# A change to a kernel

A Trainium2 kernel in raw Bass. Each change is traced through the code before it is run; then its result is given, and at the end why.

## The inputs

From the reference program:

~~~python
kernel_name = 'mk_cond_resid_d2_seqx_r8_f5f0dd'
_drawn_inputs = setup_inputs
def setup_inputs(seed: int=0):
    np.random.seed(seed)
    _w = jnp.asarray
    def _rec_inputs():
        import jax
        import jax.numpy as jnp
        _rk = jax.random.key(seed)
        x = -7.109e-05 + 0.9999 * jax.random.normal(jax.random.fold_in(_rk, 1), (64, 32, 512), jnp.float32)
        _lenS = 32 - jax.random.randint(jax.random.fold_in(_rk, 7), (64,), 0, max(1, 32 // 4) + 1, jnp.int32)
        _lenS2 = 32 - jax.random.randint(jax.random.fold_in(_rk, 8), (64,), 0, max(1, 32 // 4) + 1, jnp.int32)
        itok_B_0_15 = jax.random.randint(jax.random.fold_in(_rk, 11), (64,), 0, 16, jnp.int32)
        itok_B_0_2 = jax.random.randint(jax.random.fold_in(_rk, 12), (64,), 0, 3, jnp.int32)
        return (x, itok_B_0_15, itok_B_0_2)
    x, itok_B_0_15, itok_B_0_2 = _rec_inputs()
    def _L0_cond_setup():
        import jax, jax.numpy as jnp
        import numpy as np
        NUM_CONDITIONS = 16
        IN_CH = 32
        OUT_CH = 32
        B = 64
        T = 512
        key = jax.random.key(seed)
        k_x, k_w, k_c = jax.random.split(key, 3)
        x = jax.random.normal(k_x, (B, IN_CH, T), dtype=jnp.float32)
        bound = float(np.sqrt(6.0 / IN_CH))
        weights = jax.random.uniform(k_w, (NUM_CONDITIONS, IN_CH, OUT_CH), dtype=jnp.float32, minval=-bound, maxval=bound)
        condition = jax.random.randint(k_c, (B,), 0, NUM_CONDITIONS, dtype=jnp.int64)
        return {'x': x, 'weights': weights, 'condition': condition}
    _L0_cond_all = _L0_cond_setup()
    _L0_cond_in = {k: v for k, v in _L0_cond_all.items() if k in ('weights',)}
    del _L0_cond_all
    def _L1_cond_setup():
        import jax, jax.numpy as jnp
        import numpy as np
        B, S, D_IN, D_OUT = (4, 256, 512, 512)
        R, NUM_LABELERS = (32, 5)
        LORA_SCALING = 16 / 32
        key = jax.random.key(seed)
        k1, k2, k3, k4, k5 = jax.random.split(key, 5)
        x = jax.random.normal(k1, (B, S, D_IN), dtype=jnp.float32)
        labeler_index = jax.random.randint(k2, (B,), 0, NUM_LABELERS, dtype=jnp.int64)
        W = jax.random.normal(k3, (D_OUT, D_IN), dtype=jnp.float32) * 0.02
        lora_A = jax.random.normal(k4, (NUM_LABELERS, D_IN, R), dtype=jnp.float32) * 0.02
        lora_B_w = jax.random.normal(k5, (D_OUT, R), dtype=jnp.float32) * 0.02
        return {'x': x, 'labeler_index': labeler_index, 'W': W, 'lora_A': lora_A, 'lora_B_w': lora_B_w}
    _L1_cond_all = _L1_cond_setup()
    _L1_cond_in = {k: v for k, v in _L1_cond_all.items() if k in ('W', 'lora_A', 'lora_B_w')}
    del _L1_cond_all
    return {'x': x, 'itok_B_0_15': itok_B_0_15, 'itok_B_0_2': itok_B_0_2, 'L0_cond_weights': _L0_cond_in['weights'], 'L1_cond_W': _L1_cond_in['W'], 'L1_cond_lora_A': _L1_cond_in['lora_A'], 'L1_cond_lora_B_w': _L1_cond_in['lora_B_w']}
def setup_inputs(seed=0):
    import zlib
    import numpy as np
    out = dict(_drawn_inputs(seed))
    spreads = {}
    factors = {}
    for name, (base, spread) in spreads.items():
        noise = np.random.default_rng([zlib.crc32(name.encode()), seed]).standard_normal(out[name].shape)
        drawn = base * np.exp(spread * noise) if base else spread * noise
        out[name] = jnp.asarray(drawn.astype(out[name].dtype))
    for name, factor in factors.items():
        out[name] = (out[name] * factor).astype(out[name].dtype)
    return out
~~~

## The kernel

This version passes the check below. Lines that stand in the diff are not repeated here, as marked.

~~~python
from contextlib import ExitStack
import concourse.bass as bass
from concourse import mybir
F32 = mybir.dt.float32
F32R = mybir.dt.float32r
I32 = mybir.dt.int32
ALU = mybir.AluOpType
COPY = mybir.ActivationFunctionType.Copy
P = 128
def conditioned_lora_kernel(nc, x, cond, label, W0, W, A, Bw, out):
    B, S, T = x.shape
    NL, _, R = A.shape
    O = W.shape[0]
    BT = P // S
    TILES = B // BT
    PAIRS = TILES // 2
    C = T // P
    OC = O // P
    Q = P // R
    ROWS = 2 * P
# ... lines 21 to 35 stand in the diff
            return ctx.enter_context(nc.sbuf_tensor(name, shape, dt))
        def ps(name, shape):
            return ctx.enter_context(nc.psum_tensor(name, shape, F32))
        def sem(name):
            return ctx.enter_context(nc.semaphore(name))
        warm = sb("warm", [P, P], F32R)
        ident = sb("ident", [P, P])
# ... lines 43 to 49 stand in the diff
        ids_i = sb("ids_i", [1, 2, B], I32)
        ids_r = sb("ids_r", [1, 2, B], F32R)
        ones_r = sb("ones_r", [1, P], F32R)
        ids_all = sb("ids_all", [P, 2, B])
        w0_row = sb("w0_row", [P, TILES], I32)
        keep = sb("keep", [P, B])
        w_sb = sb("w_sb", [P, OC, T])
        a_sb = sb("a_sb", [P, NL, C, R])
        bw_sb = sb("bw_sb", [P, OC, R])
        a_rep = sb("a_rep", [P, C, 2, 2, R], F32R)
        bw_rep = sb("bw_rep", [P, OC, 2, 2, R], F32R)
        a_stack = sb("a_stack", [P, T], F32R)
        b_stack = sb("b_stack", [P, O], F32R)
        a_diff = sb("a_diff", [P, C, Q, R])
        ad_hi = sb("ad_hi", [P, C, Q, R], F32R)
        ad_lo = sb("ad_lo", [P, C, Q, R], F32R)
        m_hi = sb("m_hi", [P, C, O], F32R)
        m_lo = sb("m_lo", [P, C, O], F32R)
        w0_sel = sb("w0_sel", [P, TILES, S])
        x_rows = sb("x_rows", [P, 2, T])
        x_sb = sb("x_sb", [P, 2, 2, BT, J])
# ... lines 71 to 91 stand in the diff
        s_a0_in = sem("s_a0_in")
        s_a_in = sem("s_a_in")
# ... lines 94 to 104 stand in the diff
        s_ids_sb = sem("s_ids_sb")
        s_keep = sem("s_keep")
        s_row_of = sem("s_row_of")
        s_w0_row = sem("s_w0_row")
        s_diag = sem("s_diag")
        s_diag_right = sem("s_diag_right")
        s_adiff = sem("s_adiff")
        s_adhi = sem("s_adhi")
        s_adlo = sem("s_adlo")
        s_rep = sem("s_rep")
        s_bT = sem("s_bT")
        s_aT = sem("s_aT")
        s_b_stack = sem("s_b_stack")
        s_a_stack = sem("s_a_stack")
        s_rows_t = sem("s_rows_t")
        s_m = sem("s_m")
        s_mhi = sem("s_mhi")
        s_mlo = sem("s_mlo")
# ... lines 123 to 131 stand in the diff
        s_keptlo = sem("s_keptlo")
# ... lines 133 to 143 stand in the diff
        @blk.sync
        def _(sp):
            def load(p, slot):
# ... lines 147 to 155 stand in the diff
                sp.dma_start(w_sb[:, o], W[P * o:P * (o + 1), :]).then_inc(s_w_in[o], 16)
            sp.dma_start(x_rows[:, 1], x_tile[1]).then_inc(s_rows_in[1], 16)
# ... lines 158 to 178 stand in the diff
                           allow_small_or_imprecise_dtypes=True).then_inc(s_pool, 1)
            pool.wait_ge(s_pool, 1)
            nc.gpsimd.memset(ident[:], 0.0).then_inc(s_pool, 1)
            pool.wait_ge(s_pool, 2)
            nc.gpsimd.affine_select(out=ident[:], in_=ident[:], compare_op=ALU.not_equal, fill=1.0, base=0,
                                    pattern=[[-1, P]], channel_multiplier=1).then_inc(s_pool, 1)
            pool.wait_ge(s_pool, 3)
            nc.gpsimd.memset(fold_id[:], 0.0).then_inc(s_pool, 1)
            for j in range(Q):
                pool.wait_ge(s_pool, 4 + j)
                nc.gpsimd.affine_select(out=fold_id[:], in_=fold_id[:], compare_op=ALU.not_equal, fill=1.0,
                                        base=-R * j, pattern=[[-1, R]], channel_multiplier=1).then_inc(s_pool, 1)
            pool.wait_ge(s_cond_in, 16)
            pool.wait_ge(s_label_in, 16)
            nc.gpsimd.tensor_copy(ids_r[:], ids_i[:]).then_inc(s_ids, 1)
            for o in W_ORDER[2:]:
                pool.wait_ge(s_w_in[o], 16)
                w_diag = w_sb[:, o, P * o:P * (o + 1)]
                nc.gpsimd.tensor_tensor(w_diag, w_diag, ident[:], ALU.add).then_inc(s_diag_right, 1)
            def gather(t):
# ... lines 199 to 205 stand in the diff
            cond_v = ids_all[:, 0].rearrange("p (k b) -> p b k", b=BT)
            pool.wait_ge(s_diag_right, 2)
            for j in range(BT):
                quad = slice(R * j, R * (j + 1))
                if j:
                    pool.wait_ge(s_w0_row, j)
                nc.gpsimd.tensor_scalar(w0_row[quad], cond_v[quad, j], float(S), row_of[quad, 0:1],
                                        ALU.mult, ALU.add).then_inc(s_w0_row, 1)
            pool.wait_ge(s_w0_row, BT)
            nc.gpsimd.tensor_scalar(keep[:], ids_all[:, 1], -1.0, group[:, 0:1], ALU.add,
                                    ALU.is_equal).then_inc(s_keep, 1)
            pool.wait_ge(s_keep, 1)
            pool.wait_ge(s_a0_in, 16)
            pool.wait_ge(s_a_in, 16)
            nc.gpsimd.tensor_tensor(a_diff[:], a_sb[:, 1:NL].rearrange("p l c r -> p c l r"),
                                    a_sb[:, 0].unsqueeze(2).broadcast_to([P, C, Q, R]),
                                    ALU.subtract).then_inc(s_adiff, 1)
            pool.wait_ge(s_adiff, 1)
# ... lines 224 to 236 stand in the diff
            act.dma_start(ids_i[:, 0], cond.unsqueeze(0)).then_inc(s_cond_in, 16)
            act.dma_start(ids_i[:, 1], label.unsqueeze(0)).then_inc(s_label_in, 16)
            def split_rows(u, bank):
                act.wait_ge(s_rows_t, u + 1)
                nc.scalar.activation(xt_hi[:, 0, :, P * u:P * (u + 1)],
                                     bank[:].rearrange("p (c r) -> p c r", c=C), COPY).then_inc(s_xhi, 1)
# ... lines 243 to 262 stand in the diff
            split_rows(1, p_fold)
            split_m(1, 0)
            split_m(1, 1)
            act.wait_ge(s_adiff, 1)
            nc.scalar.activation(ad_hi[:], a_diff[:], COPY).then_inc(s_adhi, 1)
            def hi_kept(p):
                act.wait_ge(s_kept, p + 1)
                nc.scalar.activation(kept_hi[:], kept[:], COPY).then_inc(s_kepthi, 1)
# ... lines 271 to 279 stand in the diff
            stack_low(0)
# ... lines 281 to 317 stand in the diff
                nc.vector.transpose(xt[:, u].rearrange("p c (b s) -> p c b s", s=S),
                                    x_sb[:, slot, u].rearrange("p b (i c) -> p c b i", c=C)).then_inc(s_xt, 1)
            def split_rows(u, bank):
                dve.wait_ge(s_xhi, u + 1)
                cols = slice(P * u, P * (u + 1))
                nc.vector.tensor_tensor(xt_lo[:, 0, :, cols], bank[:].rearrange("p (c r) -> p c r", c=C),
                                        xt_hi[:, 0, :, cols].bitcast(F32), ALU.subtract).then_inc(s_xlo, 1)
            def split_x(t, slot, u):
                dve.wait_ge(s_xhi, t + 1)
# ... lines 327 to 336 stand in the diff
                nc.vector.tensor_tensor(kept[:].rearrange("p (b s) -> p b s", s=S),
                                        p_low[:, 0:ROWS].rearrange("p (b s) -> p b s", s=S),
                                        labels, ALU.mult).then_inc(s_kept, 1)
            def split_low(p):
                dve.wait_ge(s_kepthi, p + 1)
                nc.vector.tensor_tensor(kept_lo[:], kept[:], kept_hi[:].bitcast(F32),
                                        ALU.subtract).then_inc(s_keptlo, 1)
# ... lines 344 to 354 stand in the diff
            nc.vector.tensor_copy(ones_r[:], warm[0:1, :].bitcast(F32)).then_inc(s_ids, 1)
            dve.wait_ge(s_bw_in, 16)
            bw_two = bw_sb[:].unsqueeze(2).broadcast_to([P, OC, 2, R])
            nc.vector.tensor_copy(bw_rep[:, :, 0], bw_two).then_inc(s_rep, 1)
            dve.wait_ge(s_rep, 1)
            nc.vector.tensor_tensor(bw_rep[:, :, 1], bw_two, bw_rep[:, :, 0].bitcast(F32),
                                    ALU.subtract).then_inc(s_rep, 1)
            dve.wait_ge(s_a0_in, 16)
            a_two = a_sb[:, 0].unsqueeze(2).broadcast_to([P, C, 2, R])
            nc.vector.tensor_copy(a_rep[:, :, :, 0], a_two).then_inc(s_rep, 1)
            dve.wait_ge(s_rep, 3)
            nc.vector.tensor_tensor(a_rep[:, :, :, 1], a_two, a_rep[:, :, :, 0].bitcast(F32),
                                    ALU.subtract).then_inc(s_rep, 1)
            def diag_w(k):
                o = W_ORDER[k]
                dve.wait_ge(s_w_in[o], 16)
                w_diag = w_sb[:, o, P * o:P * (o + 1)]
                nc.vector.tensor_tensor(w_diag, w_diag, ident[:], ALU.add).then_inc(s_diag, 1)
# ... lines 373 to 382 stand in the diff
            nc.vector.tensor_copy(ids_all[:].rearrange("p u b -> p (u b)"), p_fold[:, 0:2 * B]).then_inc(s_ids_sb, 1)
            split_rows(0, p_low)
# ... lines 385 to 409 stand in the diff
            split_x(2, 1, 0)
            split_x(3, 1, 1)
            dve.wait_ge(s_keep, 1)
            keep_low(0)
            split_low(0)
            dve.wait_ge(s_x_in[0], 16 * Q)
            transpose_x(0, 0)
            dve.wait_ge(s_keptlo, 1)
            keep_low(1)
# ... lines 419 to 460 stand in the diff
            def low_pair(slot, waits=False):
                for c in range(C):
                    mm(p_low[:, 0:ROWS], ad_hi[:, c], xt_hi[:, slot, c], start=(c == 0), stop=False)
                    mm(p_low[:, 0:ROWS], ad_hi[:, c], xt_lo[:, slot, c], start=False, stop=False)
                if waits:
                    pe.wait_ge(s_adlo, 1)
                for c in range(C):
                    last = mm(p_low[:, 0:ROWS], ad_lo[:, c], xt_hi[:, slot, c], start=False, stop=(c == C - 1))
                last.then_inc(s_low, 1)
            def main_tile(bank, slot, u, cols=slice(0, O), half=None):
                to = bank[:, cols]
                rows = slice(P * u, P * (u + 1))
                for c in range(C):
                    if half is not None:
                        pe.wait_ge(s_mlo, 2 * half + c // 2 + 1)
                    mm(to, xt_hi[:, slot, c, rows], m_hi[:, c, cols], start=(c == 0 and half != 1), stop=False)
                    mm(to, xt_hi[:, slot, c, rows], m_lo[:, c, cols], start=False, stop=False)
                    mm(to, xt_lo[:, slot, c, rows], m_hi[:, c, cols], start=False, stop=False)
            def fold_pair():
                mm(p_fold[:, 0:ROWS], fold_to[:, 0], kept_hi[:], start=True, stop=False)
                mm(p_fold[:, 0:ROWS], fold_to[:, 1], kept_lo[:], start=False, stop=True).then_inc(s_fold, 1)
# ... lines 482 to 503 stand in the diff
            def transpose_rows(u, bank):
                pe.wait_ge(s_rows_in[u], 16)
                rows_t = x_rows[:, u].rearrange("p (t c) -> p c t", c=C)
                for c in range(C):
                    last = mm(bank[:, P * c:P * (c + 1)], rows_t[:, c], ident[:], start=(c == 0), stop=(c == C - 1),
                              is_transpose=True)
                last.then_inc(s_rows_t, 1)
            pe.wait_ge(s_warm, 1)
            for i in range(WARM):
                mm(p_low[:], warm[:], warm[:].unsqueeze(1).broadcast_to([P, 4, P]), start=True, stop=True)
            def transpose_groups(bank, source):
                for c in range(C):
                    last = mm(bank[:, P * c:P * (c + 1)], source[:, c].bitcast(F32), ident[:], start=(c == 0),
                              stop=(c == C - 1), is_transpose=True)
                return last
            def spread_ids():
                pe.wait_ge(s_ids, 2)
                mm(p_fold[:, 0:2 * B], ones_r[:], ids_r[:].rearrange("p u b -> p (u b)"), start=True,
# ... lines 522 to 530 stand in the diff
            transpose_w(0)
            pe.wait_ge(s_diag, 2)
            transpose_w(1)
            pe.wait_ge(s_b_stack, 1)
            pe.wait_ge(s_a_stack, 1)
            lora_half(0)
            pe.wait_ge(s_diag_right, 1)
            transpose_w(2)
            pe.wait_ge(s_diag_right, 2)
            transpose_w(3)
            pe.wait_ge(s_ids_sb, 1)
# ... lines 542 to 604 stand in the diff
    import concourse.bacc as bacc
    from concourse.bass_utils import run_bass_kernel_spmd
    nc = bacc.Bacc("TRN2", target_bir_lowering=False, num_devices=1)
    arrays, args = {}, []
    for name in _INS:
        a = np.ascontiguousarray(inputs[name])
        arrays[f"in_{name}"] = a
        args.append(nc.dram_tensor(f"in_{name}", a.shape, mybir.dt.from_np(a.dtype), kind="ExternalInput").ap())
    shape = inputs["x"].shape
    out = nc.dram_tensor("out_0", shape, F32, kind="ExternalOutput").ap()
    conditioned_lora_kernel(nc, *args, out)
    r = run_bass_kernel_spmd(nc, [arrays], core_ids=[0])
    return r.results[0]["out_0"]
~~~

## The check

Each version is built for the chip and then run in the instruction-level simulator with its race detector on. The run must end, and the outputs must be finite and agree with the reference within bounds. A version can fail by a data race, a semaphore race, a deadlock, NaN or inf, wrong values, a read of memory that it has not written, or a refusal by the build. The simulator fills memory that was never written with NaN and refuses most reads of bytes that still belong to an earlier tile.

## Change 1, to the kernel above

~~~diff
--- before.py
+++ after.py
@@ -21,15 +21,15 @@
     WARM = 6
     H = O // 2
     W_ORDER = (1, 0, 3, 2)
-    LOOPS = PAIRS // 2 - 1
+    QUADS = PAIRS // 2
+    E = O // 4
     assert S == R == 32 and NL == Q + 1 and T == O == 512
     J = T // Q
     assert J == P and C == J // R and C == Q
     x_pair = x.rearrange("(k b) s (q j) -> k q s b j", b=2 * BT, q=Q)
     x_tile = x.rearrange("(k b) s t -> k (b s) t", b=BT)
     A_cols = A.rearrange("l (p c) r -> p l (c r)", c=C)
-    out_pair = out.rearrange("(k u b) s t -> k (b s) u t", u=2, b=BT)
-    out_tile = out.rearrange("(k b) s t -> k (b s) t", b=BT)
+    out_rows = out.rearrange("(k b) s t -> k s b t", b=BT)
     W0_rows = W0.rearrange("n c d -> (n c) d")
     with ExitStack() as ctx:
         def sb(name, shape, dt=F32):
@@ -43,7 +43,6 @@
         fold_id = sb("fold_id", [P, R])
         fold_parts = sb("fold_parts", [P, 2, 2, 2, R])
         fold_to = sb("fold_to", [P, 2, 2, 2, R], F32R)
-        block = sb("block", [P, BT])
         p_num = sb("p_num", [P, 1])
         group = sb("group", [P, 1])
         row_of = sb("row_of", [P, 1])
@@ -71,21 +70,20 @@
         xt = sb("xt", [P, 2, C, P])
         xt_hi = sb("xt_hi", [P, 2, C, ROWS], F32R)
         xt_lo = sb("xt_lo", [P, 2, C, ROWS], F32R)
-        mix = sb("mix", [P, 2, 2, S])
-        diag = sb("diag", [P, 2, 2, BT, S])
-        diag_hi = sb("diag_hi", [P, 2, 2, BT, S], F32R)
-        diag_lo = sb("diag_lo", [P, 2, 2, BT, S], F32R)
-        u_hi = sb("u_hi", [P, 2, O], F32R)
-        u_lo = sb("u_lo", [P, 2, O], F32R)
+        mix = sb("mix", [P, 4, S])
+        u_sb = sb("u_sb", [P, 4, O])
         kept = sb("kept", [P, ROWS])
         kept_hi = sb("kept_hi", [P, ROWS], F32R)
         kept_lo = sb("kept_lo", [P, ROWS], F32R)
         low_stack = sb("low_stack", [P, ROWS], F32R)
-        y_sb = sb("y_sb", [P, TILES, O])
-        p_u = [ps(f"p_u{i}", [P, O]) for i in range(4)]
-        p_y = [ps(f"p_y{i}", [P, O]) for i in range(2)]
+        y_sb = sb("y_sb", [P, QUADS - 1, BT, O])
+        y_two = sb("y_two", [P, BT, H])
+        y_one = sb("y_one", [P, 2, BT, E])
+        p_y = [ps(f"p_y{i}", [P, O]) for i in range(4)]
+        p_u = [ps(f"p_u{i}", [P, O]) for i in range(2)]
         p_low = ps("p_low", [P, O])
         p_fold = ps("p_fold", [P, O])
+        p_end = [p_u[0], p_u[1], p_low, p_fold]
         s_cond_in = sem("s_cond_in")
         s_label_in = sem("s_label_in")
         s_bw_in = sem("s_bw_in")
@@ -94,11 +92,10 @@
         s_w_in = [sem(f"s_w_in{i}") for i in range(OC)]
         s_rows_in = [sem(f"s_rows_in{i}") for i in range(2)]
         s_x_in = [sem(f"s_x_in{i}") for i in range(2)]
-        s_w0_in = [sem(f"s_w0_in{i}") for i in range(2)]
+        s_w0_in = [sem(f"s_w0_in{i}") for i in range(QUADS)]
         s_y_out = sem("s_y_out")
         s_warm = sem("s_warm")
         s_pool = sem("s_pool")
-        s_dve = sem("s_dve")
         s_group = sem("s_group")
         s_ids = sem("s_ids")
         s_ids_all = sem("s_ids_all")
@@ -123,9 +120,6 @@
         s_xt = sem("s_xt")
         s_xhi = sem("s_xhi")
         s_xlo = sem("s_xlo")
-        s_diag32 = sem("s_diag32")
-        s_diaghi = sem("s_diaghi")
-        s_diaglo = sem("s_diaglo")
         s_low = sem("s_low")
         s_kept = sem("s_kept")
         s_kepthi = sem("s_kepthi")
@@ -133,11 +127,15 @@
         s_fold = sem("s_fold")
         s_stack = sem("s_stack")
         s_u = sem("s_u")
-        s_uhi = sem("s_uhi")
-        s_ulo = sem("s_ulo")
+        s_u_even = sem("s_u_even")
+        s_u_odd = sem("s_u_odd")
+        s_mix = sem("s_mix")
+        s_two = sem("s_two")
+        s_one = sem("s_one")
+        s_end_act = sem("s_end_act")
+        s_end_dve = sem("s_end_dve")
         s_y = sem("s_y")
         s_y_copied = sem("s_y_copied")
-        s_last = sem("s_last")
         left, right = slice(0, H), slice(H, O)
         halves = (left, right)
         blk = ctx.enter_context(nc.Block())
@@ -147,9 +145,13 @@
                 for q in range(Q):
                     sp.dma_start(x_sb[R * q:R * (q + 1), slot].rearrange("s u b j -> s (u b) j"),
                                  x_pair[p, q]).then_inc(s_x_in[slot], 16)
-            def store(p):
-                sp.wait_ge(s_y_copied, 2 * p + 2)
-                sp.dma_start(out_pair[p], y_sb[:, bass.ds(2 * p, 2)]).then_inc(s_y_out, 16)
+            def store(k):
+                sp.wait_ge(s_y_copied, BT * (k + 1))
+                for j in range(4):
+                    sp.dma_start(out_rows[4 * k + j], y_sb[S * j:S * (j + 1), k]).then_inc(s_y_out, 16)
+            def load_next(p):
+                sp.wait_ge(s_xt, 2 * (p - 2))
+                load(p, p % 2)
             sp.dma_start(bw_sb[:], Bw.rearrange("(o p) r -> p o r", p=P)).then_inc(s_bw_in, 16)
             sp.dma_start(x_rows[:, 0], x_tile[0]).then_inc(s_rows_in[0], 16)
             for o in W_ORDER:
@@ -158,21 +160,28 @@
             sp.dma_start(a_sb[:, 1:NL].rearrange("p l c r -> p l (c r)"), A_cols[:, 1:NL]).then_inc(s_a_in, 16)
             load(1, 1)
             load(2, 0)
-            with sp.Fori(0, LOOPS - 1) as g:
-                for slot in (1, 0):
-                    sp.wait_ge(s_xt, 2 * (2 * g + 2 - slot))
-                    load(2 * g + 4 - slot, slot)
-                    store(2 * g + 1 - slot)
-            sp.wait_ge(s_xt, 2 * (PAIRS - 3))
-            load(PAIRS - 1, 1)
-            store(PAIRS - 4)
-            store(PAIRS - 3)
-            store(PAIRS - 2)
-            sp.wait_ge(s_y_copied, TILES - 1)
-            sp.dma_start(out_tile[TILES - 2], y_sb[:, TILES - 2]).then_inc(s_y_out, 16)
-            sp.wait_ge(s_last, 2)
-            sp.dma_start(out_tile[TILES - 1], y_sb[:, TILES - 1]).then_inc(s_y_out, 16)
-            sp.wait_ge(s_y_out, 16 * (PAIRS + 1))
+            load_next(3)
+            load_next(4)
+            load_next(5)
+            store(0)
+            load_next(6)
+            load_next(7)
+            store(1)
+            store(2)
+            sp.wait_ge(s_two, BT)
+            for j in range(4):
+                sp.dma_start(out_rows[TILES - 4 + j // 2][:, :, halves[j % 2]],
+                             y_two[S * j:S * (j + 1)]).then_inc(s_y_out, 16)
+            sp.wait_ge(s_one, BT)
+            for j in range(4):
+                sp.dma_start(out_rows[TILES - 2][:, :, E * j:E * (j + 1)],
+                             y_one[S * j:S * (j + 1), 0]).then_inc(s_y_out, 16)
+            sp.wait_ge(s_end_act, 2)
+            sp.wait_ge(s_end_dve, 2)
+            for j in range(2):
+                sp.dma_start(out_rows[TILES - 1][:, :, E * j:E * (j + 1)],
+                             y_one[S * j:S * (j + 1), 1]).then_inc(s_y_out, 16)
+            sp.wait_ge(s_y_out, 16 * (4 * (QUADS - 1) + 12))
         @blk.gpsimd
         def _(pool):
             nc.gpsimd.iota(p_num[:], pattern=[[0, 1]], base=0, channel_multiplier=1,
@@ -199,7 +208,7 @@
                 nc.gpsimd.indirect_dma_start(
                     out=w0_sel[:, t, :], out_offset=None, in_=W0_rows,
                     in_offset=bass.IndirectOffsetOnAxis(ap=w0_row[:, t:t + 1], axis=0),
-                ).then_inc(s_w0_in[t // 2 % 2], 16)
+                ).then_inc(s_w0_in[t // 4], 16)
             pool.wait_ge(s_group, BT)
             pool.wait_ge(s_row_of, 1)
             pool.wait_ge(s_ids_sb, 1)
@@ -224,13 +233,19 @@
             pool.wait_ge(s_adhi, 1)
             nc.gpsimd.tensor_tensor(ad_lo[:], a_diff[:], ad_hi[:].bitcast(F32), ALU.subtract).then_inc(s_adlo, 1)
             pool.wait_ge(s_w0_row, BT)
-            gather(0)
-            gather(1)
-            for p in range(1, PAIRS):
-                if p >= 2:
-                    pool.wait_ge(s_diag32, p - 1)
-                gather(2 * p)
-                gather(2 * p + 1)
+            for t in range(6):
+                gather(t)
+            def mix_of(k):
+                pool.wait_ge(s_w0_in[k], 64)
+                if k:
+                    pool.wait_ge(s_y, k)
+                nc.gpsimd.tensor_tensor(mix[:], w0_sel[:, 4 * k:4 * k + 4],
+                                        fold_id[:].unsqueeze(1).broadcast_to([P, 4, S]), ALU.add).then_inc(s_mix, 1)
+            mix_of(0)
+            for t in range(6, TILES):
+                gather(t)
+            for k in range(1, QUADS):
+                mix_of(k)
         @blk.scalar
         def _(act):
             act.dma_start(a_sb[:, 0].rearrange("p c r -> p (c r)"), A_cols[:, 0]).then_inc(s_a0_in, 16)
@@ -243,20 +258,20 @@
             def split_x(t, slot, u):
                 act.wait_ge(s_xt, t - 1)
                 nc.scalar.activation(xt_hi[:, slot, :, P * u:P * (u + 1)], xt[:, u], COPY).then_inc(s_xhi, 1)
-            def split_u(n, u, bank, cols=slice(0, O)):
-                act.wait_ge(s_u, n + 1)
-                nc.scalar.activation(u_hi[:, u, cols], bank[:, cols], COPY).then_inc(s_uhi, 1)
-            def copy_y(t, bank):
-                act.wait_ge(s_y, t + 1)
-                nc.scalar.activation(y_sb[:, bass.ds(t, 1)], bank[:].unsqueeze(1), COPY).then_inc(s_y_copied, 1)
+            def copy_u(t, j, bank):
+                act.wait_ge(s_u, t + 1)
+                nc.scalar.activation(u_sb[:, j], bank[:], COPY).then_inc(s_u_even, 1)
+            def copy_y(k, i):
+                act.wait_ge(s_y, k + 1)
+                nc.scalar.activation(y_sb[:, bass.ds(k, 1), i], p_y[i][:].unsqueeze(1), COPY).then_inc(s_y_copied, 1)
             def split_m(half, b):
                 act.wait_ge(s_m, 2 * half + b + 1)
                 nc.scalar.activation(m_hi[:, 2 * b:2 * b + 2, halves[half]],
-                                     p_u[2 * half + b][:].rearrange("p (c o) -> p c o", c=2), COPY).then_inc(s_mhi, 1)
+                                     p_y[2 * half + b][:].rearrange("p (c o) -> p c o", c=2), COPY).then_inc(s_mhi, 1)
             act.wait_ge(s_bT, 1)
-            nc.scalar.activation(b_stack[:], p_y[0][:], COPY, scale=0.5).then_inc(s_b_stack, 1)
+            nc.scalar.activation(b_stack[:], p_u[0][:], COPY, scale=0.5).then_inc(s_b_stack, 1)
             act.wait_ge(s_aT, 1)
-            nc.scalar.activation(a_stack[:], p_y[1][:], COPY).then_inc(s_a_stack, 1)
+            nc.scalar.activation(a_stack[:], p_u[1][:], COPY).then_inc(s_a_stack, 1)
             split_rows(0, p_low)
             split_m(0, 0)
             split_m(0, 1)
@@ -271,9 +286,6 @@
             def stack_low(p):
                 act.wait_ge(s_fold, p + 1)
                 nc.scalar.activation(low_stack[:], p_fold[:, 0:ROWS], COPY).then_inc(s_stack, 1)
-            def hi_diag(p, slot):
-                act.wait_ge(s_diag32, p + 1)
-                nc.scalar.activation(diag_hi[:, slot], diag[:, slot], COPY).then_inc(s_diaghi, 1)
             split_x(2, 1, 0)
             split_x(3, 1, 1)
             hi_kept(0)
@@ -281,37 +293,49 @@
             hi_kept(1)
             split_x(4, 0, 0)
             split_x(5, 0, 1)
-            hi_diag(0, 0)
-            split_u(0, 0, p_y[0])
-            split_u(1, 1, p_y[1])
+            copy_u(0, 0, p_u[0])
             stack_low(1)
-            hi_diag(1, 1)
-            copy_y(0, p_u[0])
-            copy_y(1, p_u[1])
-            split_u(2, 0, p_u[2])
-            split_u(3, 1, p_u[3])
-            def pair(p, slot, last=False):
+            copy_u(2, 2, p_y[2])
+            def first_pair(k):
+                p = 2 * k
                 hi_kept(p)
-                copy_y(2 * p - 2, p_y[0])
-                if not last:
-                    split_x(2 * p + 2, 1 - slot, 0)
-                copy_y(2 * p - 1, p_y[1])
+                copy_y(k - 1, 0)
+                split_x(2 * p + 2, 1, 0)
+                copy_y(k - 1, 1)
+                split_x(2 * p + 3, 1, 1)
                 stack_low(p)
-                if not last:
-                    split_x(2 * p + 3, 1 - slot, 1)
-                hi_diag(p, slot)
-                if not last:
-                    split_u(2 * p, 0, p_u[2 * slot])
-                    split_u(2 * p + 1, 1, p_u[2 * slot + 1])
-            with act.Fori(0, LOOPS - 1) as g:
-                for slot in (0, 1):
-                    pair(2 * g + 2 + slot, slot)
-            pair(PAIRS - 2, 0)
-            pair(PAIRS - 1, 1, last=True)
-            split_u(TILES - 2, 1, p_u[3], left)
-            split_u(TILES - 1, 0, p_u[2])
-            split_u(TILES, 1, p_u[0], right)
-            copy_y(TILES - 2, p_y[0])
+                copy_y(k - 1, 2)
+                copy_y(k - 1, 3)
+                copy_u(2 * p, 0, p_u[0])
+            def second_pair(k):
+                p = 2 * k + 1
+                hi_kept(p)
+                split_x(2 * p + 2, 0, 0)
+                split_x(2 * p + 3, 0, 1)
+                stack_low(p)
+                copy_u(2 * p, 2, p_u[0])
+            with act.Fori(1, QUADS - 1) as k:
+                first_pair(k)
+                second_pair(k)
+            first_pair(QUADS - 1)
+            hi_kept(PAIRS - 1)
+            for i in range(BT):
+                act.wait_ge(s_y, QUADS)
+                nc.scalar.activation(y_two[:, i], p_y[i][:, 0:H], COPY).then_inc(s_two, 1)
+                if i == 1:
+                    stack_low(PAIRS - 1)
+            copy_u(TILES - 2, 2, p_u[0])
+            for i in range(BT):
+                act.wait_ge(s_y, QUADS + 1)
+                nc.scalar.activation(y_one[:, 0, i], p_y[i][:, 0:E], COPY).then_inc(s_one, 1)
+            for i in range(2):
+                act.wait_ge(s_y, QUADS + 2)
+                nc.scalar.activation(y_one[:, 1, i], p_u[i][:, 0:E], COPY).then_inc(s_end_act, 1)
+            act.wait_ge(s_end_act, 2)
+            act.wait_ge(s_end_dve, 2)
+            for j in range(2, 4):
+                act.dma_start(out_rows[TILES - 1][:, :, E * j:E * (j + 1)],
+                              y_one[S * j:S * (j + 1), 1]).then_inc(s_y_out, 16)
         @blk.vector
         def _(dve):
             def transpose_x(slot, u):
@@ -327,10 +351,9 @@
                 cols = slice(P * u, P * (u + 1))
                 nc.vector.tensor_tensor(xt_lo[:, slot, :, cols], xt[:, u], xt_hi[:, slot, :, cols].bitcast(F32),
                                         ALU.subtract).then_inc(s_xlo, 1)
-            def split_u(n, u, bank, cols=slice(0, O)):
-                dve.wait_ge(s_uhi, n + 1)
-                nc.vector.tensor_tensor(u_lo[:, u, cols], bank[:, cols], u_hi[:, u, cols].bitcast(F32),
-                                        ALU.subtract).then_inc(s_ulo, 1)
+            def copy_u(t, j, bank, cols=slice(0, O), part=0):
+                dve.wait_ge(s_u, t + 1 + part)
+                nc.vector.tensor_copy(u_sb[:, j, cols], bank[:, cols]).then_inc(s_u_odd, 1)
             def keep_low(p):
                 dve.wait_ge(s_low, p + 1)
                 labels = keep[:, bass.ds(2 * BT * p, 2 * BT)].unsqueeze(2).broadcast_to([P, 2 * BT, S])
@@ -344,11 +367,7 @@
             nc.vector.memset(warm[:].bitcast(F32), 1.0).then_inc(s_warm, 1)
             for j in range(BT):
                 nc.vector.memset(group[R * j:R * (j + 1)], float(j)).then_inc(s_group, 1)
-            nc.vector.memset(block[:], 0.0).then_inc(s_group, 1)
             nc.vector.memset(fold_parts[:], 0.0).then_inc(s_group, 1)
-            dve.wait_ge(s_group, BT + 2)
-            for j in range(BT):
-                nc.vector.memset(block[R * j:R * (j + 1), j:j + 1], 1.0).then_inc(s_group, 1)
             dve.wait_ge(s_pool, 1)
             nc.vector.scalar_tensor_tensor(row_of[:], group[:], -float(R), p_num[:], ALU.mult,
                                            ALU.add).then_inc(s_row_of, 1)
@@ -373,10 +392,11 @@
             dve.wait_ge(s_pool, 3)
             diag_w(0)
             dve.wait_ge(s_pool, 4 + Q)
+            dve.wait_ge(s_group, BT + 1)
             for part in range(2):
                 nc.vector.tensor_copy(fold_parts[:, part, :, part],
                                       fold_id[:].unsqueeze(1).broadcast_to([P, 2, R])).then_inc(s_group, 1)
-            dve.wait_ge(s_group, 2 * BT + 4)
+            dve.wait_ge(s_group, BT + 3)
             nc.vector.tensor_copy(fold_to[:], fold_parts[:]).then_inc(s_group, 1)
             diag_w(1)
             dve.wait_ge(s_ids_all, 1)
@@ -385,25 +405,13 @@
             def split_m(half, b):
                 dve.wait_ge(s_mhi, 2 * half + b + 1)
                 two, cols = slice(2 * b, 2 * b + 2), halves[half]
-                nc.vector.tensor_tensor(m_lo[:, two, cols], p_u[2 * half + b][:].rearrange("p (c o) -> p c o", c=2),
+                nc.vector.tensor_tensor(m_lo[:, two, cols], p_y[2 * half + b][:].rearrange("p (c o) -> p c o", c=2),
                                         m_hi[:, two, cols].bitcast(F32), ALU.subtract).then_inc(s_mlo, 1)
             split_m(0, 0)
             split_m(0, 1)
             split_rows(1, p_fold)
             split_m(1, 0)
             split_m(1, 1)
-            def spread(p, slot, used):
-                dve.wait_ge(s_w0_in[slot], 32 * used)
-                nc.vector.tensor_tensor(mix[:, slot], w0_sel[:, bass.ds(2 * p, 2)],
-                                        fold_id[:].unsqueeze(1).broadcast_to([P, 2, S]), ALU.add).then_inc(s_dve, 1)
-                dve.wait_ge(s_dve, p + 1)
-                nc.vector.tensor_tensor(diag[:, slot], mix[:, slot].unsqueeze(2).broadcast_to([P, 2, BT, S]),
-                                        block[:].unsqueeze(1).unsqueeze(3).broadcast_to([P, 2, BT, S]),
-                                        ALU.mult).then_inc(s_diag32, 1)
-            def split_diag(p, slot):
-                dve.wait_ge(s_diaghi, p + 1)
-                nc.vector.tensor_tensor(diag_lo[:, slot], diag[:, slot], diag_hi[:, slot].bitcast(F32),
-                                        ALU.subtract).then_inc(s_diaglo, 1)
             dve.wait_ge(s_x_in[1], 16 * Q)
             transpose_x(1, 0)
             transpose_x(1, 1)
@@ -419,42 +427,29 @@
             transpose_x(0, 1)
             split_low(1)
             split_x(4, 0, 0)
-            spread(0, 0, used=1)
             split_x(5, 0, 1)
-            split_diag(0, 0)
-            split_u(0, 0, p_y[0])
-            split_u(1, 1, p_y[1])
-            spread(1, 1, used=1)
-            split_diag(1, 1)
-            split_u(2, 0, p_u[2])
-            split_u(3, 1, p_u[3])
-            def pair(p, slot, used, landed, last=False):
+            copy_u(1, 1, p_u[1])
+            copy_u(3, 3, p_y[3])
+            def pair(p, slot, landed, j):
                 keep_low(p)
-                if not last:
-                    dve.wait_ge(s_x_in[1 - slot], 16 * Q * landed)
-                    transpose_x(1 - slot, 0)
+                dve.wait_ge(s_x_in[1 - slot], 16 * Q * landed)
+                transpose_x(1 - slot, 0)
                 split_low(p)
-                if not last:
-                    transpose_x(1 - slot, 1)
-                    split_x(2 * p + 2, 1 - slot, 0)
-                spread(p, slot, used)
-                if not last:
-                    split_x(2 * p + 3, 1 - slot, 1)
-                split_diag(p, slot)
-                if not last:
-                    split_u(2 * p, 0, p_u[2 * slot])
-                    split_u(2 * p + 1, 1, p_u[2 * slot + 1])
-            with dve.Fori(0, LOOPS - 1) as g:
-                for slot in (0, 1):
-                    pair(2 * g + 2 + slot, slot, used=g + 2, landed=g + 2)
-            pair(PAIRS - 2, 0, used=PAIRS // 2, landed=PAIRS // 2)
-            pair(PAIRS - 1, 1, used=PAIRS // 2, landed=None, last=True)
-            split_u(TILES - 2, 1, p_u[3], left)
-            split_u(TILES - 1, 0, p_u[2])
-            split_u(TILES, 1, p_u[0], right)
-            for i, (bank, cols) in enumerate(((p_y[1], left), (p_u[1], right))):
-                dve.wait_ge(s_y, TILES + i)
-                nc.vector.tensor_copy(y_sb[:, TILES - 1, cols], bank[:, cols]).then_inc(s_last, 1)
+                transpose_x(1 - slot, 1)
+                split_x(2 * p + 2, 1 - slot, 0)
+                split_x(2 * p + 3, 1 - slot, 1)
+                copy_u(2 * p + 1, j, p_u[1])
+            with dve.Fori(1, QUADS - 1) as k:
+                pair(2 * k, 0, k + 1, 1)
+                pair(2 * k + 1, 1, k + 1, 3)
+            pair(PAIRS - 2, 0, QUADS, 1)
+            keep_low(PAIRS - 1)
+            split_low(PAIRS - 1)
+            copy_u(TILES - 1, 3, p_u[1], left)
+            copy_u(TILES - 1, 3, p_low, right, part=1)
+            for i in range(2, BT):
+                dve.wait_ge(s_y, QUADS + 2)
+                nc.vector.tensor_copy(y_one[:, 1, i], p_end[i][:, 0:E]).then_inc(s_end_dve, 1)
         @blk.tensor
         def _(pe):
             mm = nc.tensor.matmul
@@ -482,22 +477,34 @@
             def delta_tile(bank, u, cols=slice(0, O)):
                 mm(bank[:, cols], low_stack[:, P * u:P * (u + 1)], b_stack[:, cols],
                    start=False, stop=True).then_inc(s_u, 1)
-            def mix_tile(n, slot, u, to, cols=slice(0, O)):
-                pe.wait_ge(s_uhi, n + 1)
-                mm(to[:, cols], diag_hi[:, slot, u], u_hi[:, u, cols], start=True, stop=False)
-                mm(to[:, cols], diag_lo[:, slot, u], u_hi[:, u, cols], start=False, stop=False)
-                pe.wait_ge(s_ulo, n + 1)
-                mm(to[:, cols], diag_hi[:, slot, u], u_lo[:, u, cols], start=False, stop=True).then_inc(s_y, 1)
+            def mix_product(to, cols, i, j, tile, at):
+                return mm(to[S * j:S * (j + 1), cols], mix[S * i:S * (i + 1), tile], u_sb[S * i:S * (i + 1), tile, at],
+                          start=True, stop=True)
+            def mix_quad():
+                for j in range(4):
+                    for i in range(BT):
+                        last = mix_product(p_y[i], slice(0, O), i, j, j, slice(0, O))
+                last.then_inc(s_y, 1)
+            def mix_two():
+                for j in range(4):
+                    for i in range(BT):
+                        last = mix_product(p_y[i], left, i, j, j // 2, halves[j % 2])
+                last.then_inc(s_y, 1)
+            def mix_one(banks, tile):
+                for j in range(4):
+                    for i in range(BT):
+                        last = mix_product(banks[i], slice(0, E), i, j, tile, slice(E * j, E * (j + 1)))
+                last.then_inc(s_y, 1)
             def transpose_w(k):
                 half, o = k // 2, W_ORDER[k]
                 rows_t = w_sb[:, o].rearrange("p (t c) -> p c t", c=C)
                 for c in range(C):
                     at = H * (c % 2) + P * (o % 2)
-                    mm(p_u[2 * half + c // 2][:, at:at + P], rows_t[:, c], ident[:],
+                    mm(p_y[2 * half + c // 2][:, at:at + P], rows_t[:, c], ident[:],
                        start=(k % 2 == 0 and c % 2 == 0), stop=False, is_transpose=True)
             def lora_half(half):
                 for c in range(C):
-                    last = mm(p_u[2 * half + c // 2][:, H * (c % 2):H * (c % 2 + 1)], a_stack[:, P * c:P * (c + 1)],
+                    last = mm(p_y[2 * half + c // 2][:, H * (c % 2):H * (c % 2 + 1)], a_stack[:, P * c:P * (c + 1)],
                               b_stack[:, halves[half]], start=False, stop=(c % 2 == 1))
                     if c % 2 == 1:
                         last.then_inc(s_m, 1)
@@ -522,9 +529,9 @@
                    stop=True).then_inc(s_ids_all, 1)
             pe.wait_ge(s_pool, 3)
             pe.wait_ge(s_rep, 2)
-            transpose_groups(p_y[0], bw_rep).then_inc(s_bT, 1)
+            transpose_groups(p_u[0], bw_rep).then_inc(s_bT, 1)
             pe.wait_ge(s_rep, 4)
-            transpose_groups(p_y[1], a_rep).then_inc(s_aT, 1)
+            transpose_groups(p_u[1], a_rep).then_inc(s_aT, 1)
             transpose_rows(0, p_low)
             spread_ids()
             pe.wait_ge(s_diag, 1)
@@ -542,63 +549,81 @@
             transpose_rows(1, p_fold)
             lora_half(1)
             pe.wait_ge(s_xlo, 1)
-            main_tile(p_y[0], 0, 0, left, half=0)
+            main_tile(p_u[0], 0, 0, left, half=0)
             pe.wait_ge(s_xlo, 2)
-            main_tile(p_y[1], 0, 1, left, half=0)
-            main_tile(p_y[0], 0, 0, right, half=1)
+            main_tile(p_u[1], 0, 1, left, half=0)
+            main_tile(p_u[0], 0, 0, right, half=1)
             pe.wait_ge(s_adhi, 1)
             low_pair(0, waits=True)
-            main_tile(p_y[1], 0, 1, right, half=1)
+            main_tile(p_u[1], 0, 1, right, half=1)
             pe.wait_ge(s_xlo, 4)
             pe.wait_ge(s_kept, 1)
             low_pair(1)
             pe.wait_ge(s_keptlo, 1)
             fold_pair()
-            main_tile(p_u[2], 1, 0)
+            main_tile(p_y[2], 1, 0)
             pe.wait_ge(s_stack, 1)
-            delta_tile(p_y[0], 0)
-            delta_tile(p_y[1], 1)
+            delta_tile(p_u[0], 0)
+            delta_tile(p_u[1], 1)
             pe.wait_ge(s_keptlo, 2)
             fold_pair()
-            main_tile(p_u[3], 1, 1)
-            pe.wait_ge(s_diaglo, 1)
-            mix_tile(0, 0, 0, p_u[0])
-            mix_tile(1, 0, 1, p_u[1])
+            main_tile(p_y[3], 1, 1)
             pe.wait_ge(s_stack, 2)
-            delta_tile(p_u[2], 0)
-            delta_tile(p_u[3], 1)
-            def pair(p, slot, last=False):
-                pe.wait_ge(s_xlo, 2 * p + 2)
-                low_pair(slot)
-                pe.wait_ge(s_diaglo, p)
-                pe.wait_ge(s_y_copied, 2 * p - 3)
-                mix_tile(2 * p - 2, 1 - slot, 0, p_y[0])
-                main_tile(p_u[2 * slot], slot, 0)
-                pe.wait_ge(s_y_copied, 2 * p - 2)
-                mix_tile(2 * p - 1, 1 - slot, 1, p_y[1])
+            delta_tile(p_y[2], 0)
+            delta_tile(p_y[3], 1)
+            def copied(p):
+                pe.wait_ge(s_u_even, p)
+                pe.wait_ge(s_u_odd, p)
+            def mains(p, slot):
+                main_tile(p_u[0], slot, 0)
                 pe.wait_ge(s_keptlo, p + 1)
                 fold_pair()
-                if not last:
-                    main_tile(p_u[2 * slot + 1], slot, 1)
-                    pe.wait_ge(s_stack, p + 1)
-                    delta_tile(p_u[2 * slot], 0)
-                    delta_tile(p_u[2 * slot + 1], 1)
-            with pe.Fori(0, LOOPS - 1) as g:
-                for slot in (0, 1):
-                    pair(2 * g + 2 + slot, slot)
-            pair(PAIRS - 2, 0)
-            pair(PAIRS - 1, 1, last=True)
-            main_tile(p_u[3], 1, 1, left)
+                main_tile(p_u[1], slot, 1)
+                pe.wait_ge(s_stack, p + 1)
+                delta_tile(p_u[0], 0)
+                delta_tile(p_u[1], 1)
+            def first_pair(k, copies):
+                p = 2 * k
+                pe.wait_ge(s_xlo, 2 * p + 2)
+                low_pair(0)
+                copied(p)
+                pe.wait_ge(s_mix, k)
+                if copies is not None:
+                    pe.wait_ge(s_y_copied, copies)
+                mix_quad()
+                mains(p, 0)
+            def second_pair(k):
+                p = 2 * k + 1
+                pe.wait_ge(s_xlo, 2 * p + 2)
+                low_pair(1)
+                copied(p)
+                mains(p, 1)
+            first_pair(1, None)
+            second_pair(1)
+            with pe.Fori(2, QUADS - 1) as k:
+                first_pair(k, BT * (k - 1))
+                second_pair(k)
+            first_pair(QUADS - 1, BT * (QUADS - 2))
+            pe.wait_ge(s_xlo, TILES)
+            low_pair(1)
+            copied(PAIRS - 1)
+            pe.wait_ge(s_mix, QUADS)
+            pe.wait_ge(s_y_copied, BT * (QUADS - 1))
+            mix_two()
+            main_tile(p_u[0], 1, 0)
+            pe.wait_ge(s_keptlo, PAIRS)
+            fold_pair()
+            main_tile(p_u[1], 1, 1, left)
             pe.wait_ge(s_stack, PAIRS)
-            delta_tile(p_u[3], 1, left)
-            delta_tile(p_u[2], 0)
-            main_tile(p_u[0], 1, 1, right)
-            delta_tile(p_u[0], 1, right)
-            pe.wait_ge(s_diaglo, PAIRS)
-            pe.wait_ge(s_y_copied, TILES - 2)
-            mix_tile(TILES - 1, 1, 0, p_y[0])
-            mix_tile(TILES - 2, 1, 1, p_y[1], left)
-            mix_tile(TILES, 1, 1, p_u[1], right)
+            delta_tile(p_u[0], 0)
+            delta_tile(p_u[1], 1, left)
+            main_tile(p_low, 1, 1, right)
+            pe.wait_ge(s_u_even, PAIRS)
+            pe.wait_ge(s_two, BT)
+            mix_one(p_y, 2)
+            delta_tile(p_low, 1, right)
+            pe.wait_ge(s_u_odd, PAIRS + 1)
+            mix_one(p_end, 3)
 _INS = ["x", "itok_B_0_15", "itok_B_0_2", "L0_cond_weights", "L1_cond_W", "L1_cond_lora_A", "L1_cond_lora_B_w"]
 def kernel(**inputs):
     import numpy as np
~~~

### Trace

1. The hunks, in order.
- Constants: `QUADS = 4` and `E = 128` replace `LOOPS`; `out_rows` is a new view. B=64, BT=4, so TILES=16 and PAIRS=8.
- Buffers: `block`, `diag*` and `u_hi/u_lo` go. `mix [P,4,S]`, `u_sb`, `y_two`, `y_one` come. `p_y` has four banks, `p_u` two, and `p_end` aliases `p_u`, `p_low`, `p_fold`.
- Semaphores: `s_dve`, the `s_diag32`/`s_diaghi`/`s_diaglo` trio, `s_uhi`, `s_ulo`, `s_last` go; `s_u_even`, `s_u_odd`, `s_mix`, `s_two`, `s_one`, `s_end_*` come. `s_w0_in` becomes four.
- SP: unrolled loads and stores.
- Pool: `mix_of(k)`.
- ACT and DVE: new copy order.
- DVE setup: the `block` memsets and `dve.wait_ge(s_group, BT + 2)` go; a `BT + 1` wait stands later.
- PE: 32-row products in `mix_quad`, `mix_two`, `mix_one`.

2. Loop trips. The old `Fori(0, LOOPS - 1)` with LOOPS=3 had to cover pairs 2..5 before `pair(PAIRS - 2)`, so the end is exclusive. `Fori(1, QUADS - 1)` runs k=1,2, covering pairs 2..5 on ACT and DVE. PE does k=1 by hand, `Fori(2, 3)` does k=2, and then comes `first_pair(3)`. The counts agree.

3. PSUM use by the products. Product (i, j) reads partitions 32i and writes partitions 32j of bank `p_y[i]`. Can two row tiles meet in one bank? The row tile is i and the bank is indexed by i, so each bank sees one row tile of these products; the Trainium skill's PSUM page forbids different row tiles in one bank. Each bank × quadrant has one `start=True` write per round. In `mix_two` and `mix_one` likewise, j alone picks the quadrant. This closes.

4. Values. `mix[32i+c, tile]` holds the gathered W0 row plus the folded identity, and the moving operand is `u_sb` on the same rows, so the product is W0ᵀu + u for batch i. `y_sb[32j.., k, i]` goes to `out_rows[4k + j]`, shaped (s, b, t). `mix_two` takes tile j//2 and half j%2, matching the store's `TILES - 4 + j // 2`. `mix_one` takes quarter j of tiles 2 and 3, and the store agrees.

5. `mix` reuse. `mix_of(k)` waits `s_w0_in[k]` ≥ 64, four gathers of 16, the full sum. It waits `s_y` ≥ k, posted by the quad k-1 products. PE waits `s_mix` ≥ k for quad k-1 and 4 for the last. `fold_id` is read on Pool after `s_ids_sb`, which DVE posts after `dve.wait_ge(s_pool, 4 + Q)`. Closed on both sides.

6. `u_sb` and `p_u`. Tile t raises `s_u` to t+1. `copied(2)` waits both counters at 2: tiles 0 and 2 on ACT, 1 and 3 on DVE. Middle, p=4: both at 4. Last, `copied(7)`: both at 7. The tail raises `s_u` to 15 (tile 14), 16 (left) and 17 (right); the waits are 15, 16 and `t + 1 + part` = 17. `s_u_odd` ends at 9 = PAIRS+1. Nothing is short.

7. `p_y` evacuation. `s_y` runs 1, 2, 3, then 4 for `mix_two`, 5 and 6 for `mix_one`; readers wait k+1, QUADS, QUADS+1, QUADS+2. PE waits `s_y_copied` 4, 8, 12 before overwriting and `s_two` 4 before `mix_one(p_y, 2)`. For `p_end`, `p_u[0]` is covered by `s_u_even` 8, `p_u[1]` and `p_low` by `s_u_odd` 9, and `p_fold` by `s_stack` 8. At startup `p_y[2]` and `p_y[3]` hold m parts until `s_mlo` 4, which the half=1 products wait for first.

8. `xt_hi` reuse. Could ACT overwrite slot 1 while pair p-1 is read? In `first_pair`, `hi_kept(p)` follows `low_pair(p)`, which PE issues after pair p-1's mains; the TensorE page states that matmuls complete in program order. The same holds in `second_pair`. `kept_hi` and `low_stack` follow the same chain.

9. SP and deadlock. `load_next(p)` waits `s_xt` 2(p-2), the count after pair p-2's transposes. `store(0)` needs `s_y_copied` 4, reached in pair 2's ACT work, while pair 6's load is needed only at pair 5. The stores sum to 12+4+4+2+2 = 24 DMAs, and the final wait is 16·24. No cycle appears; in the tail `stack_low(7)` waits for a fold that PE issues without waiting for `s_two`.

10. The removed wait in DVE setup. Old order: `memset(warm)`, four `memset(group[...])`, memsets of `block` and `fold_parts`, `dve.wait_ge(s_group, BT + 2)`, block memsets, `dve.wait_ge(s_pool, 1)`, then `row_of` reading `group[:]`. New order: the warm memset, four group memsets (`s_group` 1..4), the `fold_parts` memset (5), `dve.wait_ge(s_pool, 1)`, then `scalar_tensor_tensor(row_of[:], group[:], ...)`. Does anything left order the read after the group memsets? `s_pool` ≥ 1 comes from Pool's iota, which waits on nothing printed from DVE. The new `dve.wait_ge(s_group, BT + 1)` stands well below, in front of the `fold_parts` copies. Pool's `wait_ge(s_group, BT)` guards only Pool's own reads.

11. Does queue order close it? The VectorE page says that the drain does not make a same-engine read-after-write safe. Its measurements say that one intervening DVE op removed the stale read, and the `fold_parts` memset does intervene, so silicon may give right numbers. That is an observation, not an ordering by semaphore, and the check runs a race detector. The new version elsewhere puts a wait in front of dependent same-engine accesses: `dve.wait_ge(s_rep, 1)` before `bw_rep[:, :, 1]`, and `s_group` `BT + 3` before `fold_to`. The next line, `tensor_copy(ones_r[:], warm[0:1, :]...)`, lost its cover too: formerly the `s_group` wait followed the warm memset, and now no wait on `s_warm` or `s_group` precedes it on DVE.

12. The rest of that hunk. After `BT + 1` = 5, the copies raise `s_group` to 7 = `BT + 3`, so `fold_to` is guarded. Only `row_of` and `ones_r` are exposed.

13. Weighing. Values, counts and banks agree throughout. The remaining fault is the DVE read of `group` (then of `warm`) with no semaphore after its writer, present on every schedule because no printed wait joins them. The forecast is a reported data race at `row_of`; the doubt is whether the detector credits DVE's own order across the intervening memset.

Verdict before the run: it fails with a data race (chance of passing: 30 in 100).

### Result

The version failed with a data race.

~~~text
RaceCondition: Single-core race (core 0)
READ(group) without proper synchronization with prior op WRITE(group) which is DVE instruction #2, but this READ is only synchronized with DVE instructions through #0.
Prior Instruction I-410 : DVE Memset out=[dt.float32@group_set:[[1, 32], [1, 1]]] mode=Const constant=0  update:S[s_group]++1
Current Instruction I-416 : DVE TensorScalarPtr wait:S[s_pool]>=1 out=[dt.float32@row_of_set:[[1, 128], [1, 1]]] in=[dt.float32@group_set:[[1, 128], [1, 1]], -32, dt.float32@p_num_set:[[1, 128], [1, 1]]] op0=AluOpType.mult reverse0=False op1=AluOpType.add reverse1=False apply_transpose=False is_tensor_scalar_addr=False is_scalar_tensor_tensor=True is_tensor_tensor_scan=False negate_second_output=False  update:S[s_row_of]++1
~~~

## Trying a fix

Step 10 found this: the READ(group) is I-416, the `row_of` op, waiting only on `s_pool`; the WRITE is I-410, a group memset. A wait for `BT + 1` there also covers step 11's `warm` read and the later `fold_parts` copies.

~~~diff
--- before.py
+++ after.py
@@ -369,4 +369,5 @@
                 nc.vector.memset(group[R * j:R * (j + 1)], float(j)).then_inc(s_group, 1)
             nc.vector.memset(fold_parts[:], 0.0).then_inc(s_group, 1)
+            dve.wait_ge(s_group, BT + 1)
             dve.wait_ge(s_pool, 1)
             nc.vector.scalar_tensor_tensor(row_of[:], group[:], -float(R), p_num[:], ALU.mult,
@@ -393,5 +394,4 @@
             diag_w(0)
             dve.wait_ge(s_pool, 4 + Q)
-            dve.wait_ge(s_group, BT + 1)
             for part in range(2):
                 nc.vector.tensor_copy(fold_parts[:, part, :, part],
~~~

Five increments, four from `group` and one from `fold_parts`, precede the moved wait, so it can be met without another engine. It orders `row_of`, `ones_r` and the `fold_parts` copies after their writers, and `BT + 3` still counts 7. No count or space changes. The remaining risk is a second race that this early stop hid, perhaps in the new tail or the reused banks; the recounted semaphores make that the smaller outcome. Chance of passing: 84 in 100.

The patched version passed the check.

The run confirms that the wait, moved up, leaves the check nothing to report, so behind the race there was no fault for the check to find that this wait leaves open; the patched version was not run on a chip. For the check this cures the fault: the reads of `group` and `warm` are now ordered by a semaphore. It gives up only a little freedom, since `row_of` also waits for the `fold_parts` memset, which it does not read.

## Why change 1 failed

The deciding rule is the check's: a read on the Vector engine needs a wait that covers its writer, or an explicit drain between the two, and a place behind the writer in the same queue is not enough by itself. Before the change, `dve.wait_ge(s_group, BT + 2)` stood after six increments and in front of `row_of`, and gave that order.

On a chip a stale read is not expected. The VectorE page of the Trainium skill has a model of held instructions, by which the `fold_parts` memset, starting in quadrant 0 after a `group` write in quadrant 3, starts only once all earlier Vector instructions have finished.

On a chip. Only the checker objects to this; by the code and the pages no harm to the result on a chip follows (not run).

The trace in hindsight. The forecast before the first run was right. Step 10 decided it: it set the moved `s_group` wait against the `row_of` read and found only `s_pool` in front. The result settles the doubt of step 13: the detector does not credit DVE queue order across the intervening memset. The second exposure named in step 11, `ones_r` reading `warm`, was not reported, since the run stopped first; in the patched version the wait covers it, because the warm memset precedes the counted memsets on the same in-order queue. The pass of the patched version agrees with steps 2 to 9, which found no other fault.

To carry over. When a change deletes or moves a semaphore wait, list every later access on that engine that the wait also covered, and check that a wait covering the earlier accesses it depends on still precedes each of them.
